# A change to a kernel

A Trainium2 kernel in raw Bass for eight cores. Each change is traced through the code before it is run; then its result is given, and at the end why.

## The inputs

From the reference program:

~~~python
kernel_name = 'mk_audio_tower_d1_tok_audfeat512_r4_e449c4'
~~~

The reference program's inputs, by name, type and shape, before any split over the cores:

~~~text
x: float32 [128, 125, 40]
L0_tok_W: float32 [128, 200]
L0_tok_b: float32 [128]
L0_tok_gamma: float32 [128]
L0_tok_beta: float32 [128]
L0_attn_W_dq: float32 [128, 64]
L0_attn_W_uq: float32 [64, 128]
L0_attn_W_qr: float32 [64, 16]
L0_attn_W_dkv: float32 [128, 85]
L0_attn_W_ukv: float32 [85, 256]
L0_attn_W_kr: float32 [128, 16]
L0_attn_W_o: float32 [128, 128]
L0_attn_q_ln_g: float32 [64]
L0_attn_q_ln_b: float32 [64]
L0_attn_kv_ln_g: float32 [85]
L0_attn_kv_ln_b: float32 [85]
L0_ffn_gate_Wk: float32 [128, 128]
L0_ffn_gate_bk: float32 [128]
L0_ffn_expert_queries: float32 [8, 128]
L0_ffn_Wqkv: float32 [8, 384, 128]
L0_ffn_bqkv: float32 [8, 384]
L0_ffn_Wo: float32 [8, 128, 128]
L0_ffn_bo: float32 [8, 128]
L0_ffn_g1: float32 [8, 128]
L0_ffn_be1: float32 [8, 128]
L0_ffn_W1: float32 [8, 512, 128]
L0_ffn_bf1: float32 [8, 512]
L0_ffn_W2: float32 [8, 128, 512]
L0_ffn_bf2: float32 [8, 128]
L0_ffn_g2: float32 [8, 128]
L0_ffn_be2: float32 [8, 128]
~~~

## The kernel

This version passes the check below. Parts that the changes do not touch are left out, as marked.

~~~python
from contextlib import ExitStack
import concourse.bass as bass
import concourse.mybir as mybir
import numpy as np
ALU = mybir.AluOpType
ACT = mybir.ActivationFunctionType
AX = mybir.AxisListType
F32 = mybir.dt.float32
BF16 = mybir.dt.bfloat16
CORES = 8
B, T_IN, D_IN, CTX = 128, 125, 40, 5
B_CORE = B // CORES
T = T_IN - CTX + 1
D = 128
H, DH = 8, 16
G = 4
NQ = B_CORE // G
STAT_GROUPS = B // G
C = G * T
E, F = 8, 512
FC = F // D
QP, KVP = D // 2, 2 * D // 3
# ... lines 23 to 25 left out
PAIRS = ((0, 0), (0, 1), (0, 2), (1, 0), (1, 1), (2, 0))
STACK = len(PAIRS) * DH
STACK_M = STACK + H
# ... lines 29 to 35 left out
HP = 32
HG = 4
UNITS = E + 1
STEPS = UNITS * G
# ... lines 40 to 49 left out
MLA_CONSTS = (
# ... lines 51 to 58 left out
def build_program(nc, args, x_dram, out):
    with ExitStack() as ctx:
        def sb(name, cols, dt=F32):
            return ctx.enter_context(nc.sbuf_tensor(name, [128, cols], dt))
        class Signal:
            all = []
            def __init__(self, name, per_group=1):
                self.sem = ctx.enter_context(nc.semaphore(name))
                self.n = per_group
                Signal.all.append(self)
            def at(self, q, k):
                return q * self.n + (self.n + k)
        log_sums, recip = sb("log_sums", 2 * T), sb("recip", 2 * T)
        const = {name: recip if name == "causal" else sb(name, n) for name, n in CONSTS}
        c_ = const
        ident, tri, rope_tab = const["ident"], const["tri"], const["rope_tab"]
        col = {n: const["cols"][:, i:i + 1] for i, n in enumerate(COLS)}
        ident_b = sb("ident_b", D, BF16)
        causal_b = sb("causal_b", 2 * T, BF16)
        minus_half = sb("minus_half", 2 * G)
        x1T = sb("x1T", E * C)
        x_slot = [x1T[0:X_ROWS, i * X_COLS:(i + 1) * X_COLS] for i in range(X_SLOTS)]
        bn = sb("bn", 8)
        h_tok, x_tok, z_tok, s_tok, xbo = (sb(n, G * D) for n in ("h_tok", "x_tok", "z_tok", "s_tok", "xbo"))
        h1_tok, acc = sb("h1_tok", G * D), sb("acc", G * D)
        x0T, xT = sb("x0T", C), sb("xT", C)
        y2, yT = sb("y2", C), [sb("yT0", C), sb("yT1", C)]
        z_cat = sb("z_cat", G * CAT)
        q_part, k_part = ([[sb(f"{n}{i}{j}", C, BF16) for j in range(3)] for i in range(2)]
                          for n in ("q_part", "k_part"))
        q_left, k_left = sb("q_left", C), sb("k_left", C)
        q_stack, k_stack = ([sb(f"{n}{i}", H * C, BF16) for i in range(2)] for n in ("q_stack", "k_stack"))
        rotary, rotary_left = sb("rotary", C), sb("rotary_left", C)
        r_part = [sb(f"r_part{j}", C, BF16) for j in range(3)]
        conv_stats = q_left[:, 0:STAT_GROUPS * 6]
# ... lines 94 to 100 stand in the diff
        a_st6, a_mv, a_veps, a_rstd = (
            sb(n, 2 * G * k) for n, k in (("a_st6", 6), ("a_mv", 2), ("a_veps", 1), ("a_rstd", 1)))
        g_max, g_sum, g_rec = sb("g_max", G), sb("g_sum", G), sb("g_rec", G)
        g_d, g_e, g_p, g_rank, g_mask = (sb(n, G * E) for n in ("g_d", "g_e", "g_p", "g_rank", "g_mask"))
        gated, rg = sb("gated", G * E), sb("rg", G)
        own_relu = [sb(f"own_relu{i}", C) for i in range(NQ)]
        other_relu = [h1T[:, i * C:(i + 1) * C] for i in range(SETS)]
        expert_ctx = [h1T[:, 0:C], h1T[:, C:2 * C]]
        mla_ctx = sb("mla_ctx", C)
# ... lines 110 to 115 left out
        psum = ctx.enter_context(nc.psum_tensor("psum", [128, 8, 512], F32))
        def signals(names, per_group=1):
            return [Signal(n, per_group) for n in names.split()]
        (conv_consts, mla_consts, expert_consts, ffn_consts, zeroed, setup_dve,
         setup_pe, setup_rs, bias_done, half_done, half_sent, unit_rows) = (
            ctx.enter_context(nc.semaphore(n))
            for n in ("conv_consts", "mla_consts", "expert_consts", "ffn_consts", "zeroed", "setup_dve", "setup_pe",
                      "setup_rs", "bias_done", "half_done", "half_sent", "unit_rows"))
        s_conv, s_relu, s_bnst = ([Signal(f"{n}{i}") for i in range(SETS)] for n in ("s_conv", "s_relu", "s_bnst"))
        s_x = [Signal(f"s_x{i}", 16) for i in range(X_SLOTS)]
        rotary_in = Signal("rotary_in", 2 * 16 * len(PAIRS))
        (hbn_done, h_out, hbnT_done, z0_done, z0T_done, x0T_done,
         catT_done,
         catT_out, mla_v, rope_proj, rope_mul, rotary_done, r_top, r_rest, r_mid, r_low,
         h1_done, z1_done, z1T_done, xT_done) = signals(
# ... lines 131 to 133 left out
        a_stats, a_aggr, a_veps_done, a_rstd_done = signals("a_stats a_aggr a_veps_done a_rstd_done", 4)
        cat_done, zcat_done = signals("cat_done zcat_done", 2)
        (keys_done, keys_out, gscore_done, gd_done, ge_done, gated_done, gTT_done, gT_done, be2_done,
         acc_init) = signals("keys_done keys_out gscore_done gd_done ge_done gated_done gTT_done gT_done be2_done acc_init")
        gchain = Signal("gchain", 13)
        v_proj = Signal("v_proj", E)
        q_proj, k_proj, v_out, wo_done = signals("q_proj k_proj v_out wo_done", UNITS)
        q_top, q_rest, q_mid, q_low = signals("q_top q_rest q_mid q_low", UNITS)
        k_top, k_rest, k_mid, k_low = signals("k_top k_rest k_mid k_low", UNITS)
        stacking = 16 * len(PAIRS)
        q_in, k_in = ([Signal(f"{n}0", stacking * (1 + E // 2)), Signal(f"{n}1", stacking * (E // 2))]
                      for n in ("q_in", "k_in"))
# ... lines 146 to 153 stand in the diff
        (down_done, gelu2_done, y_done, yT_done, stats2_done, aggr2_done, veps2_done, rstd2_done, rg_done, w_done,
         acc_done) = signals("down_done gelu2_done y_done yT_done stats2_done aggr2_done veps2_done rstd2_done "
                             "rg_done w_done acc_done", E)
        out_sent = Signal("out_sent", 16)
# ... lines 158 to 161 left out
        def bank(i, parts=128, cols=C):
            return psum[0:parts, i, 0:cols]
        def bank_tok(i, b):
            return psum[0:T, i, b * D:(b + 1) * D]
# ... lines 166 to 170 left out
        def parity(unit):
            return 0 if unit == 0 else (unit - 1) % 2
        def stack_count(unit):
            return stacking * (1 if unit == 0 else (unit - 1) // 2 + 1 + (1 - parity(unit)))
        def head(stack, h, b, rows):
            return stack[0:rows, h * C + b * T:h * C + (b + 1) * T]
        def qk_bias(unit, side):
            return col["zero"] if unit == 0 else ecol(("bq", "bk")[side], unit - 1)
        def rows_of(unit, with_max):
            return STACK_R if unit == 0 else STACK_M if with_max else STACK
        def steps_before(unit):
            return {0: -G, 1: G, 2: 0}.get(unit, (unit - 1) * G)
        def step_list(q, ahead):
            steps = [(q, e + 1, b, (e + 1) * G + b) for e in range(E) for b in range(G)]
# ... lines 185 to 192 left out
        def rest(eng, q, unit, side):
            top_, done, parts, left = ((q_top, q_rest, q_part, q_left), (k_top, k_rest, k_part, k_left))[side]
            eng.wait_ge(top_.sem, top_.at(q, unit + 1))
            eng.tensor_tensor(left[:, :], left[:, :], parts[parity(unit)][0][:, :],
                               ALU.subtract).then_inc(done.sem, 1)
        def low(eng, q, unit, side):
            mid_, done, parts, left = ((q_mid, q_low, q_part, q_left), (k_mid, k_low, k_part, k_left))[side]
            eng.wait_ge(mid_.sem, mid_.at(q, unit + 1))
            par = parity(unit)
            eng.tensor_tensor(parts[par][2][:, :], left[:, :], parts[par][1][:, :],
                               ALU.subtract).then_inc(done.sem, 1)
# ... lines 204 to 207 left out
        def _(sp):
            def load_consts(names, sem):
                for name, _ in names:
                    sp.dma_start(const[name][:, :], args[name]).then_inc(sem, 16)
            for i in range(STAT_GROUPS // X_GROUPS):
                if i >= X_SLOTS:
                    last = (i - X_SLOTS + 1) * X_GROUPS - 1
                    sp.wait_ge(s_conv[last % SETS].sem, s_conv[last % SETS].at(last // SETS, 1))
                sp.dma_start(x_slot[i % X_SLOTS], x_dram[:, i * X_COLS:(i + 1) * X_COLS]).then_inc(s_x[i % X_SLOTS].sem, 16)
                if i >= X_SLOTS - 1:
                    load_consts(MLA_CONSTS[i - X_SLOTS + 1:i - X_SLOTS + 2], mla_consts)
            load_consts(MLA_CONSTS[i - X_SLOTS + 2:], mla_consts)
            load_consts(EXPERT_CONSTS, expert_consts)
            load_consts(FFN_CONSTS, ffn_consts)
            def stack_up(q, unit):
# ... lines 223 to 228 stand in the diff
                    for side, parts, stack, ready, arrived in sides:
                        sp.wait_ge(ready[part].sem, ready[part].at(q, unit + 1))
                        sp.nop(nofuse=True)
                        for i, pair in enumerate(PAIRS):
                            if pair[side] == part:
                                sp.dma_start(stack[par][i:STACK:len(PAIRS), :],
                                             parts[par][part][:, :]).then_inc(arrived[par].sem, 16)
            def stack_rotary(n):
                sp.wait_ge(b_done.sem, b_done.at(n, -STEPS + G))
                sp.nop(nofuse=True)
                for part, ready in enumerate((r_top, r_mid, r_low)):
                    sp.wait_ge(ready.sem, ready.at(n, 1))
                    sp.nop(nofuse=True)
                    for side, stack in enumerate((q_stack[0], k_stack[0])):
                        for i, pair in enumerate(PAIRS):
                            if pair[side] == part:
                                sp.dma_start(stack[STACK_M + i:STACK_R:len(PAIRS), :],
                                             r_part[part][side * HP:side * HP + ROPE, :]).then_inc(rotary_in.sem, 16)
            def send(q, lo, hi, sem):
                sp.dma_start(out[q * G + lo:q * G + hi, :, :].rearrange("g t d -> t g d"),
# ... lines 249 to 254 left out
            def turn(q, ahead):
# ... lines 256 to 261 left out
                if ahead:
                    sp.wait_ge(acc_done.sem, acc_done.at(q, E))
                    send(q, 0, G, out_sent.sem)
                else:
                    sp.wait_ge(half_done, 1)
                    send(q, 0, G // 2, half_sent)
                    sp.wait_ge(acc_done.sem, acc_done.at(q, E))
                    send(q, G // 2, G, out_sent.sem)
            all_turns(sp, first, turn)
            sp.wait_ge(half_sent, 16)
            sp.wait_ge(out_sent.sem, out_sent.at(NQ - 1, 16))
        @block.tensor
        def _(pe):
            def conv(g):
                x = x_slot[g // X_GROUPS % X_SLOTS].rearrange("p (s t) -> p s t", t=X_SEQ)
                first_seq, shift = g % X_GROUPS * G, 0
                for j, n in enumerate(SHIFTS):
                    m = pe.matmul(bank(g % SETS), c_["conv_w"][0:n * D_IN, j * D:(j + 1) * D],
# ... lines 280 to 291 left out
            pe.wait_ge(mla_consts, 16 * len(MLA_CONSTS))
            def value_bias():
                for e in range(E):
                    m = pe.matmul(psum[:, 2 + e // 4, (e % 4) * D:(e % 4 + 1) * D], ecol("bv", e).to_broadcast([128, 128]),
                                  wslice("wo", e), start=True, stop=True)
                m.then_inc(setup_pe, 1)
            def score_max(q, unit, b, step):
                par, mla, n = parity(unit), unit == 0, rows_of(unit, False)
                if b == 0:
                    pe.wait_ge(q_in[par].sem, q_in[par].at(q, stack_count(unit)))
# ... lines 302 to 320 stand in the diff
                    at = psum[0:T, 2 + half, 0:C]
                    pe.wait_ge(freed.sem, freed.at(q, step))
                    for h in range(HG):
                        m = pe.matmul(at[:, h * T:(h + 1) * T], head(k_stack[par], half * HG + h, b, n),
                                      head(q_stack[par], half * HG + h, b, n), start=h == 0, stop=True,
                                      skip_group_check=True)
                    if mla:
                        m = pe.matmul(at, ident_b[0:T, 0:T],
# ... lines 329 to 334 stand in the diff
                    pe.wait_ge(v_out.sem, v_out.at(q, unit + 1))
                pe.wait_ge(exp_done.sem, exp_done.at(q, step + 1))
                if b % 2 == 0:
                    pe.wait_ge(norm_done.sem, norm_done.at(q, step // 2))
                pe.nop(nofuse=True)
                for part in range(2):
                    for g in range(2):
                        for j in range(H // 2):
                            h = 2 * j + g
                            at = (b * H + h) * HP - g * DH
                            of = v_one[par][0:T, at:at + HP] if part == 0 else ones[0:T, (1 - g) * DH:(1 - g) * DH + HP]
                            col_at = (2 * part + b % 2) * T
                            m = pe.matmul(psum[HP * j:HP * (j + 1), 7, col_at:col_at + T], of,
                                          probs[b % 2][0:T, h * T:(h + 1) * T], start=g == 0, stop=g == 1,
                                          skip_group_check=True)
# ... lines 350 to 355 left out
            def to_feature(src, i, signal, parts=D, base=0, width=D):
                for b in range(G):
                    m = pe.transpose(psum[0:parts, i, b * T:(b + 1) * T],
# ... lines 359 to 365 left out
            def project(w, src, i, signal, k=D, m=D, off=0):
                ins = pe.matmul(bank(i, m), w[0:k, off:off + m], src[0:k, :], start=True, stop=True)
                if signal is not None:
                    ins.then_inc(signal.sem, 1)
# ... lines 370 to 394 left out
            def a_rope(n):
                pe.wait_ge(catT_out.sem, catT_out.at(n, 1))
                pe.nop(nofuse=True)
                for k, src, rows in ((0, cqT, QP), (1, x0T, D)):
                    for i in range(2):
                        m = pe.matmul(psum[HP * k:HP * (k + 1), 6 - 2 * i, 0:C],
                                      c_["mla_rope"][0:rows, (2 * k + i) * HP:(2 * k + i + 1) * HP], src[0:rows, :],
                                      start=True, stop=True, skip_group_check=True)
                m.then_inc(rope_proj.sem, 1)
            def a_q(n, i):
                project(c_["mla_uq"], cqT, i, q_proj, k=QP)
            def a_k(n, i):
                project(c_["mla_uk"], ckvT, i, k_proj, k=KVP)
            def a_v(n):
                pe.wait_ge(q_top.sem, q_top.at(n, 1))
                for b in range(G):
                    m = pe.matmul(bank_tok(4, b), seq(ckvT, b, KVP), c_["mla_uv"][0:KVP, :], start=True, stop=True)
# ... lines 412 to 415 left out
            def first():
# ... lines 417 to 424 left out
                a_rope(0)
                pe.wait_ge(rotary_done.sem, rotary_done.at(0, 1))
# ... lines 427 to 437 stand in the diff
                        weigh(0, 0, b - 1, b - 1)
                weigh(0, 0, G - 1, G - 1)
# ... lines 440 to 445 left out
                proj_v(0, 0, 5)
                proj_q(0, 1, 4)
# ... lines 448 to 453 stand in the diff
            def turn(q, ahead):
                n = q + 1
                steps = step_list(q, ahead)
                def more(e, b):
# ... lines 458 to 471 left out
                    if e == 0:
                        if b == 0:
                            pe.wait_ge(w_done.sem, w_done.at(q, 0))
                            project(c_["gate_w"], xT, 6, keys_done)
                        if b == 1:
                            pe.wait_ge(keys_out.sem, keys_out.at(q, 1))
                            for i in range(G):
                                m = pe.matmul(psum[0:T, 6, i * E:(i + 1) * E], seq(keysT, i), c_["gate_q"][:, :],
# ... lines 480 to 520 left out
                    if ahead:
# ... lines 522 to 533 left out
                                (a_catT if e == 4 else a_rope)(n)
                        if (e, b) == (E - 1, 1):
# ... lines 536 to 542 stand in the diff
                        pe.wait_ge(w_done.sem, w_done.at(q, -1))
                    if i:
                        weigh(*steps[i - 1])
                    more(unit - 1 if unit else E, b)
                weigh(*steps[-1])
# ... lines 548 to 562 left out
                def behind(e):
# ... lines 564 to 577 left out
                    elif e == 6:
                        proj_k(n, 1, i)
# ... lines 580 to 586 stand in the diff
                for c in range(FC):
                    up(0, c)
# ... lines 589 to 591 left out
                for e in range(E):
                    for c in range(FC):
# ... lines 594 to 599 left out
                            m.then_inc(down_done.sem, 1)
                        if e + 1 < E:
# ... lines 602 to 611 stand in the diff
            all_turns(pe, first, turn)
        @block.scalar
        def _(act):
# ... lines 615 to 617 left out
            for name, _ in CONV_CONSTS:
                act.dma_start(const[name][:, :], args[name]).then_inc(conv_consts, 16)
            act.wait_ge(conv_consts, 16 * len(CONV_CONSTS))
            for g in range(STAT_GROUPS):
                i, p = divmod(g, SETS)
                act.wait_ge(s_conv[p].sem, s_conv[p].at(i, 1))
# ... lines 624 to 629 stand in the diff
                    act.wait_ge(ready.sem, ready.at(q, step + 1))
                    act.activation(probs[b % 2][0:T, half * C:(half + 1) * C], psum[0:T, 2 + half, 0:C], ACT.Exp,
                                   scale=MLA_SCALE if unit == 0 else EXP_SCALE).then_inc(done.sem, 1)
            def reciprocals(q, unit, b, step):
                if b % 2 == 0:
                    return
                pair = step // 2
                act.wait_ge(av_done.sem, av_done.at(q, step + 1))
                act.wait_ge(rec_done.sem, rec_done.at(q, pair))
                act.activation(log_sums[:, :], psum[:, 7, 2 * T:4 * T], ACT.Ln).then_inc(log_done.sem, 1)
# ... lines 640 to 642 left out
            def top(q, unit, side, i):
                par = parity(unit)
                proj, done, parts, left, low, arrived = ((q_proj, q_top, q_part, q_left, q_low, q_in),
                                                         (k_proj, k_top, k_part, k_left, k_low, k_in))[side]
                act.wait_ge(proj.sem, proj.at(q, unit + 1))
                act.wait_ge(low.sem, low.at(q, unit))
                act.activation(left[:, :], bank(i), ACT.Identity, bias=qk_bias(unit, side))
                act.wait_ge(arrived[par].sem, arrived[par].at(q, stack_count(unit) - stacking))
                act.activation(parts[par][0][:, :], bank(i), ACT.Identity,
                               bias=qk_bias(unit, side)).then_inc(done.sem, 1)
            def mid(q, unit, side):
                rest, done, parts, left = ((q_rest, q_mid, q_part, q_left), (k_rest, k_mid, k_part, k_left))[side]
                act.wait_ge(rest.sem, rest.at(q, unit + 1))
                act.activation(parts[parity(unit)][1][:, :], left[:, :], ACT.Copy).then_inc(done.sem, 1)
            def r_tops(n):
                act.wait_ge(rotary_done.sem, rotary_done.at(n, 1))
                act.wait_ge(rotary_in.sem, rotary_in.at(n, 0))
                act.activation(r_part[0][0:2 * HP, :], rotary[0:2 * HP, :], ACT.Copy).then_inc(r_top.sem, 1)
            def r_mids(n):
                act.wait_ge(r_rest.sem, r_rest.at(n, 1))
                act.activation(r_part[1][0:2 * HP, :], rotary_left[0:2 * HP, :], ACT.Copy).then_inc(r_mid.sem, 1)
            def v_copy(par, i):
                act.activation(v_one[par][0:T, :].rearrange("p (c x) -> p c x", x=HP)[:, :, 0:DH],
                               psum[0:T, i, :].rearrange("p (c x) -> p c x", x=DH), ACT.Copy).then_inc(v_out.sem, 1)
# ... lines 667 to 670 left out
            def a_h_tok(n):
                act.wait_ge(hbnT_done.sem, hbnT_done.at(n, 1))
                act.activation(h_tok[0:T, :], psum[0:T, 6, :], ACT.Copy).then_inc(h_out.sem, 1)
            def a_x0T(n):
                act.wait_ge(z0T_done.sem, z0T_done.at(n, 1))
                act.activation(x0T[:, :], bank(6), ACT.Copy).then_inc(x0T_done.sem, 1)
            def a_latents(n):
                act.wait_ge(catT_done.sem, catT_done.at(n, 1))
                act.activation(cqT[0:QP, :], bank(6, QP), ACT.Identity, bias=col["q_b"][0:QP], scale=col["q_g"][0:QP])
# ... lines 680 to 685 left out
            def a_xT_out(n, i):
                act.wait_ge(z1T_done.sem, z1T_done.at(n, 1))
                act.activation(xT[:, :], bank(i), ACT.Copy).then_inc(xT_done.sem, 1)
            def first():
# ... lines 690 to 692 left out
                act.wait_ge(mla_consts, 16 * len(MLA_CONSTS))
# ... lines 694 to 697 left out
                top(0, 0, 0, 5)
                top(0, 0, 1, 7)
                mid(0, 0, 0)
                mid(0, 0, 1)
# ... lines 702 to 708 stand in the diff
                reciprocals(0, 0, G - 1, G - 1)
                a_xT_out(0, 5)
                top(0, 1, 0, 6)
                top(0, 1, 1, 7)
                v_evac(0, 0, 5)
                mid(0, 1, 0)
                mid(0, 1, 1)
                top(0, 2, 0, 4)
# ... lines 717 to 722 stand in the diff
                def x1_out(e):
                    act.wait_ge(zsT_done.sem, zsT_done.at(q, e + 1))
                    act.activation(x1T[:, e * C:(e + 1) * C], bank(5), ACT.Identity, bias=ecol("be1", e),
                                   scale=ecol("g1", e)).then_inc(x1T_done.sem, 1)
                def more_mids(e, b):
                    after = (q, e + 3) if e + 2 < E else (n, 0)
                    if (e + 2 < E or ahead and e + 2 == E) and b in (1, 2):
                        mid(*after, b - 1)
# ... lines 731 to 739 stand in the diff
                        act.wait_ge(keys_done.sem, keys_done.at(q, 1))
                        act.activation(keysT[:, :], bank(6), ACT.Identity, bias=col["gate_b"]).then_inc(keys_out.sem, 1)
# ... lines 742 to 744 left out
                    if (e, b) == (6, 2):
                        act.wait_ge(gTT_done.sem, gTT_done.at(q, 1))
                        act.activation(gT[0:E, :], bank(4, E), ACT.Copy).then_inc(gT_done.sem, 1)
# ... lines 748 to 754 left out
                        r_mids(n)
                    if ahead and (e, b) == (E - 1, 1):
# ... lines 757 to 762 stand in the diff
                    if i:
                        reciprocals(*steps[i - 1])
# ... lines 765 to 767 left out
                reciprocals(*steps[-1])
# ... lines 769 to 778 left out
                for e in range(E):
# ... lines 780 to 789 left out
                    if ahead:
                        i = 7 - e % 2
                        if e == 2:
                            a_xT_out(n, i)
                        if 3 <= e < 7:
# ... lines 795 to 800 stand in the diff
            for t_ in v_one:
                dve.memset(t_[:, :], 0.0)
            for t_ in neg_max:
# ... lines 804 to 811 left out
            dve.wait_ge(mla_consts, 16 * len(MLA_CONSTS))
            dve.tensor_copy(ident_b[:, :], ident[:, :])
# ... lines 814 to 826 left out
            def norm_stats(q, k, sources, tiles, sigs):
# ... lines 828 to 830 left out
                for i, src in enumerate(sources):
                    ins = dve.bn_stats(t_st[0:T, 6 * i:6 * i + 6], src)
                ins.then_inc(s_stats.sem, 1)
                dve.wait_ge(s_stats.sem, s_stats.at(q, k))
                dve.nop(nofuse=True)
                for i in range(m):
                    ins = dve.bn_aggr(t_mv[0:T, 2 * i:2 * i + 2], t_st[0:T, 6 * i:6 * i + 6])
                ins.then_inc(s_aggr.sem, 1)
# ... lines 839 to 841 left out
            def standardize(pairs, t_mv, t_rstd):
                for i, (dst, src) in enumerate(pairs):
                    ins = dve.tensor_scalar(dst, src, t_mv[0:T, 2 * i:2 * i + 1], t_rstd[0:T, i:i + 1],
                                            ALU.subtract, ALU.mult)
                return ins
            ahead_tiles, ahead_sigs = (a_st6, a_mv, a_veps), (a_stats, a_aggr, a_veps_done, a_rstd_done)
            tiles = (st6, mv, veps)
# ... lines 849 to 871 stand in the diff
                dst = mla_ctx if unit == 0 else expert_ctx[(unit - 1) % 2]
                dve.wait_ge(rec_done.sem, rec_done.at(q, step // 2 + 1))
                if unit >= 3:
                    dve.wait_ge(wo_done.sem, wo_done.at(q, unit - 1))
                dve.tensor_tensor(dst[:, (b - 1) * T:(b + 1) * T], psum[:, 7, 0:2 * T], recip[:, :],
# ... lines 877 to 886 left out
            def cat_pairs(half, i):
                return [(z_cat[0:T, (2 * half + k) * CAT + o:(2 * half + k) * CAT + o + w],
                         psum[0:T, i, k * CAT + o:k * CAT + o + w])
                        for k in range(2) for o, w in ((0, QP), (QP, KVP))]
            def half_of(tile, half):
                n = tile.shape[1] // 2
                return tile[:, half * n:(half + 1) * n]
            def a_norm1(n, half, i):
                dve.wait_ge(cat_done.sem, cat_done.at(n, half + 1))
                norm_stats(n, 2 + half, [p[1] for p in cat_pairs(half, i)], [half_of(t_, half) for t_ in ahead_tiles],
                           ahead_sigs)
            def a_norm1_out(n, half, i):
                dve.wait_ge(a_rstd_done.sem, a_rstd_done.at(n, 2 + half))
                standardize(cat_pairs(half, i), half_of(a_mv, half), half_of(a_rstd, half)).then_inc(zcat_done.sem, 1)
# ... lines 901 to 909 left out
            def a_r_rest(n):
                dve.wait_ge(r_top.sem, r_top.at(n, 1))
                dve.wait_ge(r_low.sem, r_low.at(n, 0))
                dve.tensor_tensor(rotary_left[0:2 * HP, :], rotary[0:2 * HP, :], r_part[0][0:2 * HP, :],
                                  ALU.subtract).then_inc(r_rest.sem, 1)
            def a_norm2(n, i):
                dve.wait_ge(wo_done.sem, wo_done.at(n, 1))
                dve.tensor_tensor(h1_tok[0:T, :], psum[0:T, i, :], h_tok[0:T, :], ALU.add).then_inc(h1_done.sem, 1)
# ... lines 918 to 922 left out
            def first():
# ... lines 924 to 930 left out
                rest(dve, 0, 0, 1)
                low(dve, 0, 0, 1)
# ... lines 933 to 935 left out
                for i in range(2):
                    half = const["bo_rows"][:, i * 4 * D:(i + 1) * 4 * D]
                    m = dve.tensor_tensor(half, psum[:, 2 + i, :], half, ALU.add)
# ... lines 939 to 952 stand in the diff
                for unit in (1, 2):
                    rest(dve, 0, unit, 1)
# ... lines 955 to 963 stand in the diff
                count = [0]
                def link(ins):
                    count[0] += 1
                    ins.then_inc(gchain.sem, 1)
# ... lines 968 to 970 left out
                per_tok = lambda t_: t_[0:T, :].rearrange("p (b o) -> p b o", o=1).to_broadcast([T, G, E])
                def gate_scores():
                    dve.wait_ge(gscore_done.sem, gscore_done.at(q, 1))
                    sc = psum[0:T, 6, 0:G * E].rearrange("p (b e) -> p b e", b=G)
# ... lines 975 to 981 left out
                def gate_rank():
                    p_j = g_p[0:T, :].rearrange("p (b o j) -> p b o j", b=G, o=1).to_broadcast([T, G, E, E])
                    p_e = g_p[0:T, :].rearrange("p (b e o) -> p b e o", b=G, o=1).to_broadcast([T, G, E, E])
# ... lines 985 to 988 left out
                    lower = tri[0:T, :].rearrange("p (o e j) -> p o e j", o=1, e=E).to_broadcast([T, G, E, E])
# ... lines 990 to 1000 left out
                def residual(e):
                    dve.wait_ge(wo_done.sem, wo_done.at(q, e + 2))
                    dve.wait_ge(xbo_done.sem, xbo_done.at(q, e + 1))
                    dve.tensor_tensor(s_tok[0:T, :], psum[0:T, 6, :], xbo[0:T, :], ALU.add).then_inc(res_done.sem, 1)
# ... lines 1005 to 1010 left out
                    dve.wait_ge(zsT_done.sem, zsT_done.at(q, e))
                    standardize([(tok(z_tok, b), tok(s_tok, b)) for b in range(G)], mv, rstd).then_inc(zs_done.sem, 1)
# ... lines 1013 to 1021 stand in the diff
                        a_r_rest(n)
# ... lines 1023 to 1030 left out
                    if (e, b) == (7, 0):
                        dve.wait_ge(be2_done.sem, be2_done.at(q, 1))
                        dve.wait_ge(out_sent.sem, out_sent.at(q, 0))
                        dve.tensor_tensor(acc[0:T, :], psum[0:T, 6, :], h1_tok[0:T, :],
# ... lines 1035 to 1046 left out
                for i, (qq, unit, b, step) in enumerate(steps):
                    if i + 2 < len(steps):
# ... lines 1049 to 1056 stand in the diff
                    residual(E - 1)
                    first_norm(E - 1)
                    first_norm_out(E - 1)
                def second_norm(e):
# ... lines 1061 to 1068 left out
                    for b in range(G):
                        ins = dve.scalar_tensor_tensor(tok(w_tok, b), bank_tok(i, b), mv[0:T, 2 * b:2 * b + 1], g2,
                                                       ALU.subtract, ALU.mult)
                    ins.then_inc(w_done.sem, 1)
                def second_norm_out(e):
# ... lines 1074 to 1076 left out
                    for b in range(G):
                        ins = dve.scalar_tensor_tensor(tok(acc, b), tok(w_tok, b), rg[0:T, b:b + 1], tok(acc, b),
                                                       ALU.mult, ALU.add)
                        if q == NQ - 1 and e == E - 1 and b == G // 2 - 1:
                            ins.then_inc(half_done, 1)
                    ins.then_inc(acc_done.sem, 1)
                for e in range(E):
                    if ahead and e == 1:
                        a_norm2(n, 7)
                    if e:
# ... lines 1087 to 1092 stand in the diff
                    dve.tensor_tensor(yT[e % 2][:, :], y2[:, :], x1T[:, e * C:(e + 1) * C],
                                      ALU.add).then_inc(y_done.sem, 1)
                    if ahead and e == 1:
                        a_norm2_out(n)
# ... lines 1097 to 1109 stand in the diff
        def _(pool):
            for signal in Signal.all:
                pool.nop(nofuse=True).then_inc(signal.sem, signal.n)
            pool.wait_ge(mla_consts, 16 * len(MLA_CONSTS))
            for i, stack in enumerate(k_stack):
                pool.tensor_copy(stack[STACK:STACK_M, :].rearrange("p (h c) -> p h c", h=H),
# ... lines 1116 to 1123 stand in the diff
            def power(q, k, m, src, dst, veps_sig, rstd_sig):
# ... lines 1125 to 1130 stand in the diff
            def r_lows(n):
                pool.wait_ge(r_mid.sem, r_mid.at(n, 1))
                pool.tensor_tensor(r_part[2][0:2 * HP, :], rotary_left[0:2 * HP, :], r_part[1][0:2 * HP, :],
                                   ALU.subtract).then_inc(r_low.sem, 1)
            def first():
                for k in range(3):
                    ahead_power(0, k)
# ... lines 1138 to 1147 stand in the diff
                def more(e, b):
                    after = (q, e + 3) if e + 2 < E else (n, 0)
# ... lines 1150 to 1176 stand in the diff
                if ahead:
                    ahead_power(n, 3)
# ... lines 1179 to 1184 stand in the diff
            all_turns(pool, first, turn)
def layouts(n):
    f = np.float32
    def rows(*parts, cols):
        out = np.zeros((128, cols), f)
        at = 0
# ... lines 1191 to 1194 left out
    by_dim = np.arange(D).reshape(H, DH).T.ravel()
    by_dim_r = np.arange(ROPE).reshape(H, DR).T.ravel()
    def rotary_cols(w):
        return [np.pad(w[:, i], ((0, 0), (0, HP - ROPE))) for i in (by_dim_r, by_dim_r ^ 1)]
# ... lines 1199 to 1256 left out
~~~

## The check

Each version is built for the chip and then run in the instruction-level simulator with its race detector on. The run must end, and the outputs must be finite and agree with the reference within bounds. A version can fail by a data race, a semaphore race, a deadlock, NaN or inf, wrong values, a read of memory that it has not written, or a refusal by the build. The simulator fills memory that was never written with NaN and refuses most reads of bytes that still belong to an earlier tile.

## Change 1, to the kernel above

~~~diff
--- before.py
+++ after.py
@@ -94,7 +94,7 @@
         v_one = [sb("v_one0", G * H * HP), sb("v_one1", G * H * HP)]
         probs = [sb("probs0", H * T), sb("probs1", H * T)]
         ones = sb("ones", 3 * DH)
-        neg_max = [sb("neg_max0", HP, BF16), sb("neg_max1", HP, BF16)]
+        neg_max = [sb("neg_max0", D, BF16), sb("neg_max1", D, BF16)]
         neg_max_t = [sb("neg_max_t0", D, BF16), sb("neg_max_t1", D, BF16)]
         h1T = sb("h1T", FC * C)
         st6, mv, veps, rstd = sb("st6", G * 6), sb("mv", G * 2), sb("veps", G), sb("rstd", G)
@@ -146,8 +146,8 @@
         a_done, max_done, b_done, exp_done, av_done = signals("a_done max_done b_done exp_done av_done", STEPS)
         log_done, rec_done, norm_done = signals("log_done rec_done norm_done", STEPS // 2)
         b_half, exp_half = signals("b_half exp_half", STEPS)
-        max_turned, max_rows = signals("max_turned max_rows", STEPS)
-        rows_clear = Signal("rows_clear")
+        max_turned, max_out, max_rows = signals("max_turned max_out max_rows", STEPS)
+        rows_clear = Signal("rows_clear", 32)
         (xbo_done, res_done, stats_done, aggr_done, veps_done, rstd_done, zs_done, zsT_done, x1T_done) = signals(
             "xbo_done res_done stats_done aggr_done veps_done rstd_done zs_done zsT_done x1T_done", E)
         up_done, gelu1_done = signals("up_done gelu1_done", E * FC)
@@ -223,6 +223,14 @@
                 par = parity(unit)
                 sp.wait_ge(b_done.sem, b_done.at(q, steps_before(unit)))
                 sp.nop(nofuse=True)
+                if unit == 0:
+                    if q == 0:
+                        sp.wait_ge(mla_consts, 16 * len(MLA_CONSTS))
+                        sp.nop(nofuse=True)
+                    for i in range(2):
+                        sp.dma_start(q_stack[0].bitcast(F32)[STACK + i * HG:STACK + (i + 1) * HG, :].rearrange(
+                            "p (a t) -> p a t", t=T), c_["mla_uq"][QP:D, 0:T].rearrange("(p a) t -> p a t", p=HG)
+                            ).then_inc(rows_clear.sem, 16)
                 sides = ((0, q_part, q_stack, (q_top, q_mid, q_low), q_in),
                          (1, k_part, k_stack, (k_top, k_mid, k_low), k_in))
                 for part in range(3):
@@ -302,19 +310,25 @@
                     pe.wait_ge(k_in[par].sem, k_in[par].at(q, stack_count(unit)))
                     if mla:
                         pe.wait_ge(rotary_in.sem, rotary_in.at(q, rotary_in.n))
-                        pe.wait_ge(rows_clear.sem, rows_clear.at(q, 1))
+                        pe.wait_ge(rows_clear.sem, rows_clear.at(q, 32))
                 pe.wait_ge(max_done.sem, max_done.at(q, step))
-                for h in range(H):
-                    m = pe.matmul(psum[0:T, h // HG, (h % HG) * T:(h % HG + 1) * T], head(q_stack[par], h, b, n),
-                                  head(k_stack[par], h, b, n), start=h % HG == 0 or not mla, stop=True,
-                                  skip_group_check=True)
-                if mla:
-                    for half in range(2):
+                for half in (1, 0):
+                    if half == 0:
+                        pe.wait_ge(max_out.sem, max_out.at(q, step))
+                    for h in range(half * HG, (half + 1) * HG):
+                        m = pe.matmul(psum[0:T, half, (h % HG) * T:(h % HG + 1) * T], head(q_stack[par], h, b, n),
+                                      head(k_stack[par], h, b, n), start=h % HG == 0 or not mla, stop=True,
+                                      skip_group_check=True)
+                    if mla:
                         m = pe.matmul(psum[0:T, half, 0:C], ident_b[0:T, 0:T],
                                       causal_b[0:T, 0:T].rearrange("p (o k) -> p o k", o=1).to_broadcast([T, HG, T]),
                                       start=False, stop=True, skip_group_check=True)
                 m.then_inc(a_done.sem, 1)
-            def scores_by_key(q, unit, b, step):
+            def turn_max(q, unit, b, step):
+                pe.wait_ge(max_done.sem, max_done.at(q, step + 1))
+                pe.matmul(psum[:, 0, 0:T], neg_max[b % 2][0:T, :], ident_b[0:T, 0:T], start=True, stop=True,
+                          skip_group_check=True).then_inc(max_turned.sem, 1)
+            def scores_by_key(q, unit, b, step, following=None):
                 par, mla, n = parity(unit), unit == 0, rows_of(unit, True)
                 pe.wait_ge(max_rows.sem, max_rows.at(q, step + 1))
                 for half, (freed, ready) in enumerate(((exp_half, b_half), (exp_done, b_done))):
@@ -329,6 +343,8 @@
                                       causal_b[0:T, T:2 * T].rearrange("p (o k) -> p o k", o=1).to_broadcast([T, HG, T]),
                                       start=False, stop=True, skip_group_check=True)
                     m.then_inc(ready.sem, 1)
+                    if half == 0 and following:
+                        turn_max(*following)
             def weigh(q, unit, b, step):
                 par = parity(unit)
                 if b == 0:
@@ -427,11 +443,12 @@
                 a_v(0)
                 value_bias()
                 score_max(0, 0, 0, 0)
+                turn_max(0, 0, 0, 0)
                 score_max(0, 0, 1, 1)
                 for b in range(G):
                     if b == 0:
                         pe.wait_ge(bias_done, 1)
-                    scores_by_key(0, 0, b, b)
+                    scores_by_key(0, 0, b, b, (0, 0, b + 1, b + 1) if b + 1 < G else None)
                     if b + 2 < G:
                         score_max(0, 0, b + 2, b + 2)
                     if b:
@@ -448,6 +465,7 @@
                 pe.wait_ge(q_top.sem, q_top.at(0, 2))
                 proj_k(0, 1, 6)
                 score_max(0, 1, 0, G)
+                turn_max(0, 1, 0, G)
                 score_max(0, 1, 1, G + 1)
                 pe.wait_ge(q_top.sem, q_top.at(0, 3))
                 pe.wait_ge(k_top.sem, k_top.at(0, 3))
@@ -536,7 +554,7 @@
                             pe.wait_ge(v_out.sem, v_out.at(q, E + 1))
                             a_v(n)
                 for i, (qq, unit, b, step) in enumerate(steps):
-                    scores_by_key(qq, unit, b, step)
+                    scores_by_key(qq, unit, b, step, steps[i + 1] if i + 1 < len(steps) else None)
                     if i + 2 < len(steps):
                         score_max(*steps[i + 2])
                     if i == 1:
@@ -580,7 +598,7 @@
                     elif e == 7:
                         proj_v(n, 0, i)
                 pe.wait_ge(x1T_done.sem, x1T_done.at(q, 1))
-                pe.wait_ge(max_done.sem, max_done.at(n if ahead else q, G if ahead else STEPS))
+                pe.wait_ge(max_out.sem, max_out.at(n if ahead else q, G if ahead else STEPS))
                 pe.wait_ge(exp_done.sem, exp_done.at(n if ahead else q, G if ahead else STEPS))
                 if q == 0:
                     pe.wait_ge(ffn_consts, 16 * len(FFN_CONSTS))
@@ -602,10 +620,12 @@
                             up(e + 1, c)
                         if c == 1 and e:
                             tail(e - 1)
+                        if c == 1 and e == E - 1 and ahead:
+                            score_max(n, 1, 0, G)
                     if ahead:
                         behind(e)
                 if ahead:
-                    score_max(n, 1, 0, G)
+                    turn_max(n, 1, 0, G)
                 tail(E - 1)
                 if ahead:
                     score_max(n, 1, 1, G + 1)
@@ -624,6 +644,11 @@
                 if g >= NQ:
                     act.wait_ge(s_bnst[p].sem, s_bnst[p].at(i, 0))
                 act.activation(relu_tile(g)[:, :], bank(p), ACT.Relu, bias=col["conv_b"]).then_inc(s_relu[p].sem, 1)
+            def max_rows_out(q, unit, b, step):
+                act.wait_ge(max_turned.sem, max_turned.at(q, step + 1))
+                act.wait_ge(max_rows.sem, max_rows.at(q, step - 1))
+                act.activation(neg_max_t[b % 2][STACK:STACK_M, 0:T], psum[STACK:STACK_M, 0, 0:T],
+                               ACT.Copy).then_inc(max_out.sem, 1)
             def exps(q, unit, b, step):
                 act.wait_ge(av_done.sem, av_done.at(q, step - 1))
                 for half, (ready, done) in enumerate(((b_half, exp_half), (b_done, exp_done))):
@@ -702,7 +727,10 @@
                 r_tops(0)
                 r_mids(0)
                 a_v_out(0)
+                max_rows_out(0, 0, 0, 0)
                 for b in range(G):
+                    if b + 1 < G:
+                        max_rows_out(0, 0, b + 1, b + 1)
                     exps(0, 0, b, b)
                     if b:
                         reciprocals(0, 0, b - 1, b - 1)
@@ -717,6 +745,7 @@
                 mid(0, 2, 0)
                 top(0, 2, 1, 6)
                 mid(0, 2, 1)
+                max_rows_out(0, 1, 0, G)
             def turn(q, ahead):
                 n = q + 1
                 steps = step_list(q, ahead)
@@ -731,9 +760,8 @@
                 def more(e, b):
                     after = (q, e + 3) if e + 2 < E else (n, 0)
                     if e + 2 < E or ahead and e + 2 == E:
-                        if b == 0:
-                            top(*after, 0, 4)
-                            top(*after, 1, 5)
+                        if b < 2:
+                            top(*after, b, 4 + b)
                     if b == 1 and e + 1 < E:
                         v_evac(q, e + 1, 4)
                     if (e, b) == (0, 0):
@@ -757,6 +785,8 @@
                         a_v_out(n)
                 exp_log_table()
                 for i, (qq, unit, b, step) in enumerate(steps):
+                    if i + 1 < len(steps):
+                        max_rows_out(*steps[i + 1])
                     exps(qq, unit, b, step)
                     if b == 2:
                         more_mids(unit - 1 if unit else E, b)
@@ -795,6 +825,7 @@
                             top(n, *((1, 0), (1, 1), (2, 0), (2, 1))[e - 3], i)
                         if e == 7:
                             v_evac(n, 0, i)
+                            max_rows_out(n, 1, 0, G)
             all_turns(act, first, turn)
         @block.vector
         def _(dve):
@@ -849,23 +880,9 @@
             def row_max(q, unit, b, step):
                 dve.wait_ge(a_done.sem, a_done.at(q, step + 1))
                 dve.wait_ge(max_turned.sem, max_turned.at(q, step - 1))
-                dve.tensor_reduce(neg_max[b % 2][0:T, 0:H].rearrange("p (a h) -> p a h", a=2),
+                dve.tensor_reduce(neg_max[b % 2][0:T, STACK:STACK_M].rearrange("p (a h) -> p a h", a=2),
                                   psum[0:T, 0:2, 0:C].rearrange("p a (h k) -> p a h k", h=HG),
                                   AX.X, ALU.max, negate=True).then_inc(max_done.sem, 1)
-            def max_out(q, unit, b, step):
-                dve.wait_ge(max_done.sem, max_done.at(q, step + 1))
-                dve.wait_ge(max_rows.sem, max_rows.at(q, step - 1))
-                for i in range(D // HP):
-                    ins = dve.transpose(neg_max_t[b % 2][STACK:128, i * HP:(i + 1) * HP],
-                                        neg_max[b % 2][i * HP:(i + 1) * HP, :])
-                ins.then_inc(max_turned.sem, 1)
-                dve.wait_ge(max_turned.sem, max_turned.at(q, step + 1))
-                if unit == 0 and b == 0:
-                    dve.wait_ge(rows_clear.sem, rows_clear.at(q, 1))
-                rows = q_stack[parity(unit)][STACK:STACK_M, :].rearrange("p (h c) -> p h c", h=H)
-                dve.tensor_copy(rows[:, :, b * T:(b + 1) * T],
-                                neg_max_t[b % 2][STACK:STACK_M, 0:T].rearrange("p (o t) -> p o t", o=1).to_broadcast(
-                                    [H, H, T])).then_inc(max_rows.sem, 1)
             def norm_ctx(q, unit, b, step):
                 if b % 2 == 0:
                     return
@@ -939,14 +956,11 @@
                 m.then_inc(bias_done, 1)
                 for b in range(2):
                     row_max(0, 0, b, b)
-                    max_out(0, 0, b, b)
                 for b in range(G):
                     if b + 2 < G:
                         row_max(0, 0, b + 2, b + 2)
                     if b:
                         norm_ctx(0, 0, b - 1, b - 1)
-                    if b + 2 < G:
-                        max_out(0, 0, b + 2, b + 2)
                 norm_ctx(0, 0, G - 1, G - 1)
                 a_norm2(0, 6)
                 a_norm2_out(0)
@@ -955,9 +969,7 @@
                     low(dve, 0, unit, 1)
                     if unit == 1:
                         row_max(0, 1, 0, G)
-                        max_out(0, 1, 0, G)
                 row_max(0, 1, 1, G + 1)
-                max_out(0, 1, 1, G + 1)
             def turn(q, ahead):
                 n = q + 1
                 steps = step_list(q, ahead)
@@ -1013,9 +1025,6 @@
                 def more(e, b):
                     if ahead and (e, b) == (0, 0):
                         a_hbn(n)
-                    if ahead and (e, b) == (7, 0):
-                        dve.wait_ge(b_done.sem, b_done.at(q, E * G))
-                        dve.memset(q_stack[0][STACK:STACK_M, :], 0.0).then_inc(rows_clear.sem, 1)
                     if ahead and (e, b) in ((3, 0), (4, 0)):
                         a_norm1_out(n, e - 3, 6)
                     if ahead and (e, b) == (6, 0):
@@ -1049,8 +1058,6 @@
                         row_max(*steps[i + 2])
                     if i:
                         norm_ctx(*steps[i - 1])
-                    if i + 2 < len(steps):
-                        max_out(*steps[i + 2])
                     more(unit - 1 if unit else E, b)
                 norm_ctx(*steps[-1])
                 if not ahead:
@@ -1087,6 +1094,8 @@
                         second_norm(e - 1)
                     if 0 < e < E - 1:
                         second_norm_out(e - 1)
+                    if ahead and e == E - 1:
+                        row_max(n, 1, 0, G)
                     dve.wait_ge(gelu2_done.sem, gelu2_done.at(q, e + 1))
                     if e:
                         dve.wait_ge(yT_done.sem, yT_done.at(q, e - 1))
@@ -1097,13 +1106,10 @@
                 if not ahead:
                     second_norm_out(E - 2)
                 if ahead:
-                    row_max(n, 1, 0, G)
-                    max_out(n, 1, 0, G)
                     second_norm_out(E - 2)
                 second_norm(E - 1)
                 if ahead:
                     row_max(n, 1, 1, G + 1)
-                    max_out(n, 1, 1, G + 1)
                 second_norm_out(E - 1)
             all_turns(dve, first, turn)
         @block.gpsimd
@@ -1116,8 +1122,6 @@
                                  ident[STACK:STACK_M, STACK:STACK_M].rearrange("p (h o) -> p h o", o=1).to_broadcast(
                                      [H, H, C])).then_inc(unit_rows, 1)
                 pool.wait_ge(unit_rows, i + 1)
-            pool.memset(q_stack[0][STACK:STACK_M, :], 0.0).then_inc(rows_clear.sem, 1)
-            pool.wait_ge(rows_clear.sem, rows_clear.at(0, 1))
             pool.wait_ge(zeroed, 1)
             pool.wait_ge(setup_dve, 2)
             pool.tensor_tensor(bn[:, 3:4], bn[:, 2:3], minus_half[:, 0:1], ALU.pow).then_inc(setup_rs, 1)
@@ -1125,6 +1129,14 @@
                 pool.wait_ge(veps_sig.sem, veps_sig.at(q, k))
                 pool.tensor_tensor(dst[0:T, 0:m], src[0:T, 0:m], minus_half[0:T, 0:m],
                                    ALU.pow).then_inc(rstd_sig.sem, 1)
+            def spread_max(q, unit, b, step):
+                pool.wait_ge(max_out.sem, max_out.at(q, step + 1))
+                if unit == 0 and b == 0:
+                    pool.wait_ge(rows_clear.sem, rows_clear.at(q, 32))
+                rows = q_stack[parity(unit)][STACK:STACK_M, :].rearrange("p (h c) -> p h c", h=H)
+                pool.tensor_copy(rows[:, :, b * T:(b + 1) * T],
+                                 neg_max_t[b % 2][STACK:STACK_M, 0:T].rearrange("p (o t) -> p o t", o=1).to_broadcast(
+                                     [H, H, T])).then_inc(max_rows.sem, 1)
             def ahead_power(n, k):
                 at = G if k == 2 else 0
                 power(n, k + 1, G, a_veps[:, at:at + G], a_rstd[:, at:at + G], a_veps_done, a_rstd_done)
@@ -1138,10 +1150,13 @@
                 rest(pool, 0, 0, 0)
                 low(pool, 0, 0, 0)
                 r_lows(0)
+                for b in range(G):
+                    spread_max(0, 0, b, b)
                 ahead_power(0, 3)
                 for unit in (1, 2):
                     rest(pool, 0, unit, 0)
                     low(pool, 0, unit, 0)
+                spread_max(0, 1, 0, G)
             def turn(q, ahead):
                 n = q + 1
                 steps = step_list(q, ahead)
@@ -1150,27 +1165,28 @@
                     split = e + 2 < E or ahead and e + 2 == E
                     if ahead and (e, b) == (6, 0):
                         r_lows(n)
-                    if split and b == 0:
-                        rest(pool, *after, 0)
-                        rest(pool, *after, 1)
                     if e > 0 and b == 1:
                         power(q, e, G, veps, rstd, veps_done, rstd_done)
-                    if split and b == 1:
-                        low(pool, *after, 0)
-                    if split and b == 2:
-                        low(pool, *after, 1)
+                    if split and b < 2:
+                        rest(pool, *after, b)
+                    if split and b > 1:
+                        low(pool, *after, b - 2)
                     if e < E and b == 2:
                         if e == 0:
                             pool.wait_ge(z1_done.sem, z1_done.at(q, 1))
                         if e == 0 and q == 0:
                             pool.wait_ge(bias_done, 1)
                         pool.wait_ge(res_done.sem, res_done.at(q, e))
-                        for i in range(G):
+                    if e < E and b > 1:
+                        for i in range(2 * b - 4, 2 * b - 2):
                             ins = pool.tensor_tensor(tok(xbo, i), tok(x_tok, i), wslice("bo_rows", e)[0:T], ALU.add)
+                    if e < E and b == 3:
                         ins.then_inc(xbo_done.sem, 1)
                     if ahead and (e, b) in ((0, 3), (2, 3), (3, 3)):
                         ahead_power(n, {0: 0, 2: 1, 3: 2}[e])
-                for _, unit, b, _ in steps:
+                for i, (_, unit, b, _) in enumerate(steps):
+                    if i + 1 < len(steps):
+                        spread_max(*steps[i + 1])
                     more(unit - 1 if unit else E, b)
                 if not ahead:
                     more(E, 1)
@@ -1179,6 +1195,8 @@
                 for e in range(E):
                     if ahead and e > 2 and e < 7:
                         rest(pool, n, *((1, 0), (1, 1), (2, 0), (2, 1))[e - 3])
+                    if ahead and e == E - 1:
+                        spread_max(n, 1, 0, G)
                     power(q, e + 1, G, veps, rstd, veps2_done, rstd2_done)
                     if ahead and e > 2 and e < 7:
                         low(pool, n, *((1, 0), (1, 1), (2, 0), (2, 1))[e - 3])
~~~

### Trace

1. The diff, in order.
- `neg_max` grows from HP to D columns.
- New signal `max_out`; `rows_clear` becomes 32 per group.
- SP: two DMAs write `q_stack[0]` rows 96..103 from `mla_uq` rows 64..127.
- PE: `score_max` does bank 1, then bank 0 behind `max_out`; `turn_max` writes bank 0; `scores_by_key` takes `following`.
- PE FFN: wait on `max_out`; `score_max(n, 1, 0, G)` moves into e = 7, c = 1.
- ACT: `max_rows_out`; `top` split over b = 0, 1.
- DVE: `max_out` function and both clears go; `row_max` writes columns 96..103 and moves earlier.
- Pool: `spread_max`; first memset removed; `rest`, `low` and `xbo` spread over b.

2. Does `neg_max[b % 2][0:T, :]` read unwritten columns? `row_max` writes 96..103 only. The loop `for t_ in neg_max:` in the DVE prologue remains, with its body left out. A whole-tile clear would cover the new width, but its exact slice is not printed. Growth is 2 × 96 × 2 = 384 bytes per partition.

3. Is the turn legal? The operands are bf16: lhsT [121, 128], rhs [121, 121], output [128, 121] fp32 in one bank. Output row 96 + h holds the negated maximum of head h. ACT reads `psum[STACK:STACK_M, 0, 0:T]` and writes bf16 to SBUF. Pool then touches only SBUF, so it has no PSUM operand.

4. Bank 0 order for step s: `row_max(s)` reads banks 0 and 1. `turn_max(s)` waits `max_done.at(q, s + 1)`, so that read has ended. ACT waits `max_turned.at(q, s + 1)`. `score_max(s + 1)` waits `max_done.at(q, s + 1)` before bank 1 and `max_out.at(q, s + 1)` before bank 0. With s = 0, q = 0 and n = 36 that is value 37 for each. The Trainium skill guards PSUM by bank and quadrant between engines; these waits do so.

5. Buffers by parity. `neg_max[b % 2]` is rewritten at step s behind `max_turned.at(q, s - 1)`, which covers turn s - 2. `neg_max_t[b % 2]` is rewritten behind `max_rows.at(q, s - 1)`, which covers spread s - 2. Both distances match two buffers.

6. Start of the pipeline: PE issues score 0, turn 0, score 1, keys 0 half 0, turn 1, keys 0 half 1, score 2. ACT issues out 0, out 1, exps 0. Score 1 half 0 needs out 0, which needs turn 0, issued before it. Keys 0 needs spread 0, which needs out 0. Turn 1 needs `row_max(1)`, which needs score 1. ACT's out 1 precedes exps 0, and turn 1 does not need exps 0. The trip runs.

7. Middle trip i: keys i half 0 needs spread i (Pool trip i - 1) and the previous exp half. Turn i + 1 needs row max i + 1 (DVE trip i - 1). ACT out i + 1 then exps i. Score i + 2 half 0 needs out i + 1. Weigh i - 1 needs exps i - 1. No edge points to a later trip. At the last trip `following` is None and out and spread are skipped together.

8. Does a split `top` block PE? The k part now comes at b = 1, behind exps of that step. A PE wait on it inside `more(e, 0)` would stop; those lines are left out. Pool agrees: `rest(pool, *after, b)` at b = 0, 1, `low` at b = 2, 3, with ACT mids at b = 1, 2. Each needs only its own or an earlier trip. For xbo, b = 2 gives i = 0, 1 and b = 3 gives 2, 3, with the increment at b = 3 after all four.

9. FFN end. `score_max(n, 1, 0, G)` writes banks 0 and 1 at e = 7, c = 1. The down product for c = 1 needs GELU c = 1, whose wait is left out; the guard before `up(0, c)` fits up tiles in banks 0 to 3. `up(e + 1, c)` is not issued at e = 7. DVE does `row_max` before waiting on GELU 2 of e = 7; it needs only the score. PE turns after `behind(7)`, ACT evacuates after `v_evac`, and Pool spreads before power 8. Power 8 feeds the second norm of e = 7, which follows `tail(7)`, after the turn. No cycle. Score G + 1 half 0 waits `max_out.at(n, G + 1)`, given by that ACT call.

10. `rows_clear`: primed with 32, two DMAs add 16 each, and waits use 32q + 64, the complete total. Neither waiter uses an intermediate value. SP first waits `b_done.at(q, -G)`, value 36q + 32, so unit 7, the last user of parity 0 before unit 0, is finished. Pool writes columns of b only after `score_max` of b, so score 1 still sees zeros in its columns.

11. Shape of the clear: destination rows have 3872 bf16 = 1936 fp32 = 16 × 121. The source, 64 rows × 121, becomes [4, 16, 121]. The counts agree, and `mla_uq` uses only 64 rows as weights (`k=QP`); padding is zero by `layouts`, as far as printed. `q == 0` waits for the constants.

12. Does the source address those rows? `"(p a) t -> p a t"` puts 16 partitions per p in dim 0 and one partition per a in dim 1. The Trainium skill's DMA page says such an SBUF-side pattern builds but takes the partition from dim 0 only, so the chip would run along the row past `mla_uq` into later tensors. Those could be nonzero, and the score rows would be spoiled. In flat indexing the read is exactly the 64 zero rows. The skill also says the back end bounds the whole pattern against the tensor, which this one satisfies. The printed text does not tell which reading the simulator takes. This stays open as the one real hazard.

13. Rotary rows from 104 upward are not touched by the clear, and `k_stack` unit rows are still made by Pool. The removed Pool memset is replaced, for every group, by the DMA of step 10.

14. Weighing: the pipeline, banks and counts close on every path printed. The riskiest new access is the clear's source; it gives zeros under flat indexing and nonzero bytes under the chip's rule. The bounds and the simulated check lean to flat handling, so a narrow pass is forecast, with wrong values or a refusal as the alternative.

Verdict before the run: it passes the check (chance of passing: 60 in 100).

### Result

The version was refused by the build.

~~~text
AssertionError: Cannot rearrange SBTensorHandle or PSumTensorHandle across different partitions
  line 278, in _: all_turns(sp, first, turn)
  line 189, in all_turns: first()
  line 259, in first: stack_up(0, 0)
  line 232, in stack_up: "p (a t) -> p a t", t=T), c_["mla_uq"][QP:D, 0:T].rearrange("(p a) t -> p a t", p=HG)
~~~

## Trying a fix

Step 12 singled out this access, the source view of the clear: `"(p a) t -> p a t"` with `p=HG` regroups the 64 partitions of `c_["mla_uq"][QP:D, 0:T]` as 4 x 16, and the message's "across different partitions" at line 232 refuses exactly that. A repair needs a source keeping its partitions in dim 0 and the 32 increments.

~~~diff
--- before.py
+++ after.py
@@ -230,5 +230,6 @@
                     for i in range(2):
                         sp.dma_start(q_stack[0].bitcast(F32)[STACK + i * HG:STACK + (i + 1) * HG, :].rearrange(
-                            "p (a t) -> p a t", t=T), c_["mla_uq"][QP:D, 0:T].rearrange("(p a) t -> p a t", p=HG)
+                            "p (a t) -> p a t", t=T), c_["mla_uq"][QP:QP + HG, 0:T].rearrange(
+                                "p (o t) -> p o t", o=1).to_broadcast([HG, H * C // (2 * T), T])
                             ).then_inc(rows_clear.sem, 16)
                 sides = ((0, q_part, q_stack, (q_top, q_mid, q_low), q_in),
~~~

Four source partitions now stay in dim 0, and each repeats its 121 words 16 times, which matches 1936 fp32 words per destination row. Two DMAs still supply 32. A DMA source may repeat. Rows 64 to 67 are likely zero padding, since `layouts` starts from zeros. The build stopped before PE, ACT, DVE and Pool code, so a later race, ordering fault or unwritten `neg_max` column may have been hidden; passing remains more likely. Chance of passing: 70 in 100.

The patched version failed with a data race.

~~~text
RaceCondition: Serialization hazard (Pool instruction with Q7 core 6 reading SBUF partitions 96-111 then Pool instruction with Q7 core 0 reading SBUF partitions 96-111): the earlier instruction is Pool instruction #23 and engine Pool is only synchronized with Pool instructions through #22 when the current instruction issues; two Q7 cores both reading, or both writing, the same 16 SBUF partitions at the same time can corrupt data and hang the Pool engine (seen on trn2 hardware). Make the Pool engine wait for the earlier instruction's completion before it issues the current one.
Earlier instruction:
I-14974 :  PL TensorTensor wait:S[q_mid]>=12 out=[dt.bfloat16@q_part12_set:[[484, 128], [1, 484]]] in=[dt.float32@q_left_set:[[484, 128], [1, 484]], dt.bfloat16@q_part11_set:[[484, 128], [1, 484]]] op=AluOpType.subtract  update:S[q_low]++1
Current instruction:
[cut]
~~~

### A second try, on top of the first

The first fault is gone: the build ends, and a race that it hid shows. The earlier instruction is `low(pool, 0, 2, 0)`: `q_mid` starts at 9, so its wait is 12. It covers 128 partitions, so core 6 reads 96-111. The current instruction is cut, but `spread_max(0, 1, 0, G)` follows, and its copy starts at `STACK`, partition 96, where core 0 reads. It waits for `max_out`, which does not depend on unit 2's low part. The change set this off by moving the copy to Pool. A repair must have every earlier Pool instruction finished before each copy, and the copy before the next one. `xbo` adds at b = 2 signal nothing, so a signalled memset over all cores before each copy serves every call; a wait on `max_rows` closes the other side.

~~~diff
--- before.py
+++ after.py
@@ -108,4 +108,5 @@
         expert_ctx = [h1T[:, 0:C], h1T[:, C:2 * C]]
         mla_ctx = sb("mla_ctx", C)
+        pool_mark = sb("pool_mark", 8)
         w_tok = s_tok
         g_gt, g_ge = yT[0][:, 0:G * E * E], y2[:, 0:G * E * E]
@@ -149,4 +150,5 @@
         max_turned, max_out, max_rows = signals("max_turned max_out max_rows", STEPS)
         rows_clear = Signal("rows_clear", 32)
+        pool_clear = ctx.enter_context(nc.semaphore("pool_clear"))
         (xbo_done, res_done, stats_done, aggr_done, veps_done, rstd_done, zs_done, zsT_done, x1T_done) = signals(
             "xbo_done res_done stats_done aggr_done veps_done rstd_done zs_done zsT_done x1T_done", E)
@@ -1131,5 +1133,10 @@
                 pool.tensor_tensor(dst[0:T, 0:m], src[0:T, 0:m], minus_half[0:T, 0:m],
                                    ALU.pow).then_inc(rstd_sig.sem, 1)
+            marks = [0]
             def spread_max(q, unit, b, step):
+                marks[0] += 1
+                pool.memset(pool_mark[:, 0:1], 0.0).then_inc(pool_clear, 1)
+                pool.wait_ge(pool_clear, marks[0])
+                pool.nop(nofuse=True)
                 pool.wait_ge(max_out.sem, max_out.at(q, step + 1))
                 if unit == 0 and b == 0:
@@ -1139,4 +1146,6 @@
                                  neg_max_t[b % 2][STACK:STACK_M, 0:T].rearrange("p (o t) -> p o t", o=1).to_broadcast(
                                      [H, H, T])).then_inc(max_rows.sem, 1)
+                pool.wait_ge(max_rows.sem, max_rows.at(q, step + 1))
+                pool.nop(nofuse=True)
             def ahead_power(n, k):
                 at = G if k == 2 else 0
~~~

Each core takes Pool instructions in order, so the memset's completion shows that all earlier shares are done, and the wait on `max_rows` holds later instructions off the copy. Both new waits name increments already issued on Pool, so they close no cycle. The costs are 32 bytes per partition and one semaphore. Printed code gives no totals for either. Another race in the FFN or a value fault may still be hidden, but a pass is likelier. Chance of passing: 70 in 100.

The patched version passed the check.

The pass confirms both cures for the check; the patched version was not run on a chip. The memset and the waits were not tested apart, and between copies that follow one another they add order that the rule does not ask for. "every earlier Pool instruction" is too wide: `r_part[2][0:2 * HP, :]` stops at partition 63, and successive copies share one core. That rows 64 to 67 are zero rests partly on left-out lines of `layouts`.

## Why change 1 failed

The builder lets a view of an `SBTensorHandle`, as here, split columns but not the partition axis. The earlier version had no such view to refuse; it cleared these rows with memsets.

The second fault has its own rule. Pool's cores are counted from the operand's start partition, so two instructions with different starts can put different cores on the same 16 partitions, and program order does not hold one core back for another. Where both read, or both write, those partitions, the first must have completed before the second issues. Before the change, DVE did this copy in `max_out`, and Pool's own work at `STACK` was followed by waits on `unit_rows` and `rows_clear`.

On a chip. The build refuses this version, so no program exists and nothing reaches a chip.

The trace in hindsight. Step 12 found the right expression and the right feature, then took from the Trainium skill's DMA page that such a pattern "builds", and asked only how the simulator would read it. This library's `rearrange` refuses the view first.

Step 11 had already passed the shape on its count alone, "The counts agree", without asking whether the partition axis may be split. The printed code had the warning: the other SBUF rearranges printed keep `p` as their first axis, and the one that moves the first axis is on the DRAM `out`.

Step 12 also called its access "the one real hazard". The run of the first try shows another. Step 3 cleared the Pool copy because it has no PSUM operand, and did not look at its start partition. Steps 8 and 9 ordered the Pool calls for progress only. Step 1 gives DVE "both clears", but the diff takes one memset from DVE and the other from Pool. The removed lines showed the need: the old memset at `STACK` was followed by its own wait.

Step 14 took the back end's bounds test as a sign of flat handling, which that test does not show, and ranked wrong values beside refusal.

The recounted values in steps 4 and 10 (37, 36q + 32, 32q + 64) hold.

To carry over. When a change adds a `rearrange` to an SBUF or PSUM slice, check that the partition axis stays whole as the first axis. A split such as `"(p a) t -> p a t"` of an `SBTensorHandle` or `PSumTensorHandle` is refused by the builder even when the element counts agree.
